# A change to a kernel

A Trainium2 kernel in raw Bass. Each change is traced through the code before it is run; then its result is given, and at the end why.

## The inputs

From the reference program:

~~~python
kernel_name = 'mk_recurrent_d2_jaxref_r4_3d0aa8'
~~~

The reference program's inputs, by name, type and shape:

~~~text
L0_attn_x: float32 [4, 2048, 256]
L0_attn_Ws: float32 [16, 256]
L0_attn_bs: float32 [16]
L0_attn_Wi: float32 [16, 256]
L0_attn_bi: float32 [16]
L0_attn_Wo: float32 [256, 16]
L0_attn_bo: float32 [256]
L0_attn_Wg: float32 [256, 256]
L0_attn_bg: float32 [256]
L0_attn_ln_w: float32 [256]
L0_attn_ln_b: float32 [256]
L0_attn_A: float32 [16, 16]
L0_ffn_Win: float32 [256, 64]
L0_ffn_bin_: float32 [64]
L0_ffn_W1: float32 [64, 16]
L0_ffn_b1: float32 [64, 16]
L0_ffn_W2: float32 [64, 16]
L0_ffn_b2: float32 [64]
L0_ffn_Wout: float32 [64, 256]
L0_ffn_bout: float32 [256]
L1_attn_Wq: float32 [256, 256]
L1_attn_bq: float32 [256]
L1_attn_Wk: float32 [256, 256]
L1_attn_bk: float32 [256]
L1_attn_Wv: float32 [256, 256]
L1_attn_bv: float32 [256]
L1_ffn_wg: float32 [256, 8]
L1_ffn_w1: float32 [8, 256, 1024]
L1_ffn_b1: float32 [8, 1024]
L1_ffn_w2: float32 [8, 1024, 256]
L1_ffn_b2: float32 [8, 256]
~~~

## The kernel

This version passes the check below. Parts that the changes do not touch are left out, as marked.

~~~python
from contextlib import ExitStack
import concourse.bass as bass
from concourse import mybir
P = 128
B, S, D = 4, 2048, 256
KD = D // P
N = B * S
NT = S // P
M, INNER = 64, 16
NR = INNER // 2
NS = 16
GRP = 32
# ... lines 13 to 16 left out
BANK = 512
H, DK = 16, 16
E, TOPK = 8, 2
HID = 1024
HT = HID // P
CAP = TOPK * N // E
NG = N // P
BLK = 4
GRPS = CAP // (BLK * P)
# ... lines 26 to 33 left out
I32 = mybir.dt.int32
F16 = mybir.dt.float16
BF16 = mybir.dt.bfloat16
ALU = mybir.AluOpType
ACT = mybir.ActivationFunctionType
AX = mybir.AxisListType
C_ID, C_UP, C_ONE, C_IOTA, C_P, C_SAT, C_E = 0, P, 2 * P, 3 * P, 4 * P, 4 * P + 1, 4 * P + 2
C_G = C_E + E
C_ALL = C_G + TOPK * NG
def constants():
    import numpy as np
    c = np.zeros((P, C_ALL), np.float32)
    c[:, C_ID:C_ID + P] = np.eye(P)
    c[:, C_UP:C_UP + P] = np.triu(np.ones((P, P)), 1)
    c[:, C_ONE:C_ONE + P] = 1
    c[:, C_IOTA:C_IOTA + P] = np.arange(P)
    c[:, C_P] = np.arange(P) + 1
    c[NS::GRP, C_SAT] = SAT
    c[:, C_E:C_E + E] = np.arange(E)
    c[:, C_G:] = np.arange(TOPK * NG)
    return c
class Shared:
    pass
def program(nc, args):
    v = Shared()
# ... lines 59 to 65 stand in the diff
            return at.enter_context(nc.sbuf_tensor(name, shape, dt))
        v.sem = lambda name: stack.enter_context(nc.semaphore(name))
        v.x_in = v.sem("x_in")
        v.cst = sb("cst", [P, C_ALL])
        v.ident = v.cst[:, C_ID:C_ID + P]
        v.ones = v.cst[:, C_ONE:C_ONE + P]
        v.iota = v.cst[:, C_IOTA:C_IOTA + P]
        v.prod_st = sb("prod_st", [P, NT, B * D])
        v.x_st = sb("x_st", [P, NT, B * D])
# ... lines 75 to 94 left out
        v.woa = sb("woa", [P, D], at=early)
        v.bout3 = sb("bout3", [P, D], BF16, at=early)
        v.one3 = sb("one3", [P, P], BF16, at=early)
        v.at_blk = sb("at_blk", [P, P], at=early)
        v.u_st = sb("u_st", [P, L, NCH], at=early)
        prepare(nc, v)
        mix(nc, v)
        recur(nc, v)
# ... lines 103 to 112 stand in the diff
            route(nc, v)
            experts(nc, v)
        combine(nc, v)
def prepare(nc, v):
    ident, cst = v.ident, v.cst
    with ExitStack() as c:
        def sb(name, shape, dt=F32):
            return c.enter_context(nc.sbuf_tensor(name, shape, dt))
        def psum(name, shape):
            return c.enter_context(nc.psum_tensor(name, shape, F32))
        sem = v.sem
# ... lines 124 to 189 left out
        with nc.Block() as block:
            @block.gpsimd
            def _(pool):
                for n, t in enumerate((rs, ri, ra, bsi, v.wo_pad)):
                    pool.memset(t[:], 0.0).then_inc(cleared, 1)
                    pool.wait_ge(cleared, n + 1)
            @block.sync
            def _(sp):
                for dst, src in loads:
                    sp.dma_start(dst, src).then_inc(loaded, 16)
                sp.wait_ge(loaded, ALL)
            @block.scalar
            def _(act):
                for b in range(B):
                    act.dma_start(v.x_st[:, :, b * D:(b + 1) * D],
                                  v.x[b].rearrange("(t p) d -> p t d", p=P)).then_inc(v.x_in, 16)
                act.wait_ge(cleared, NCLEAR)
                for dst, src in cleared_loads:
                    act.dma_start(dst, src).then_inc(loaded, 16)
            @block.tensor
            def _(pe):
# ... lines 211 to 223 left out
                pe.transpose(ps[5][:, 0:P], ra[:, :], ident).then_inc(turned, 1)
# ... lines 225 to 228 left out
                pe.transpose(ps[7][:, 0:E * HT], b1r[:, :], ident[0:E * HT, 0:E * HT]).then_inc(turned, 1)
# ... lines 230 to 241 left out
            def _(dve):
# ... lines 243 to 247 left out
                def linked(ins):
                    done[0] += 1
                    ins.then_inc(link, 1)
                    dve.wait_ge(link, done[0])
# ... lines 252 to 313 left out
def pairs(eng, body, first=0):
# ... lines 315 to 329 left out
def mix(nc, v):
    ident = v.ident
    with ExitStack() as c:
        def sb(name, shape, dt=F32):
            return c.enter_context(nc.sbuf_tensor(name, shape, dt))
        def psum(name, shape):
            return c.enter_context(nc.psum_tensor(name, shape, F32))
        sem = v.sem
# ... lines 338 to 358 left out
        passed = sem("a_passed")
# ... lines 360 to 386 left out
        with nc.Block() as block:
            @block.gpsimd
            def _(pool):
# ... lines 390 to 406 left out
                def body(i, u, more, two_more):
                    if more:
                        scales(2 * i + u + 1, 1 - u)
                pairs(pool, body)
            @block.vector
            def _(dve):
                for s in (p_done, y_ready, u_evac):
                    dve.sem_inc(s, 1)
                def measure(t, reused=True):
# ... lines 416 to 421 left out
                    dve.sem_inc(passed, 1)
# ... lines 423 to 433 left out
                def finish(t, u):
# ... lines 435 to 438 left out
                    dve.sem_inc(passed, 1)
# ... lines 440 to 442 left out
                    dve.sem_inc(passed, 1)
# ... lines 444 to 447 left out
                def body(i, u, more, two_more):
                    t = 2 * i + u
                    first = isinstance(i, int) and t == 0
# ... lines 451 to 468 left out
                    dve.sem_inc(passed, 1)
# ... lines 470 to 474 left out
                    dve.sem_inc(passed, 1)
# ... lines 476 to 480 left out
            def _(act):
                act.preload_act_table_set("silu_and_others")
                for s in (gT_ready, sf_ready):
                    act.sem_inc(s, 1)
                def evac(t):
                    act.wait_ge(t_done, t + 1)
                    act.activation(xnT[:, :, :], pT[:, :, :], ACT.Copy).then_inc(t_evac, 1)
                evac(0)
                def body(i, u, more, two_more):
                    t = 2 * i + u
                    act.wait_ge(s_done, t + 1)
                    act.sem_inc(passed, 1)
                    act.activation(s2[:, :], pS[:, :], ACT.Copy).then_inc(s2_ready, 1)
                    for r in range(HALF):
                        act.activation(low[r][:, :], pS[:, :], ACT.Relu, bias=v.bb[:, r:r + 1],
                                       scale=v.w1c[:, r:r + 1]).then_inc(low_ready, 1)
                    act.wait_ge(kan_done, t + 1)
                    act.wait_ge(z_done, t + 1)
                    act.activation(gT[:, :], pGU[:, :], ACT.Identity, bias=v.gconst[:, 0:1]).then_inc(gT_ready, 1)
                    if more:
                        evac(t + 1)
                    act.wait_ge(y_ready, t + 1 + 1)
                    act.sem_inc(passed, 1)
                    act.activation(v.prod_st[:, t, :], v.prod_st[:, t, :], ACT.Tanh, scale=0.5).then_inc(thy_ready, 1)
                    act.wait_ge(z_done, t + 1 + 1)
                    act.wait_ge(p_done, t + 1)
                    act.activation(sf[:, :], pZ[:, :, :].rearrange("p b d -> p (b d)"), ACT.Silu).then_inc(sf_ready, 1)
                pairs(act, body)
            @block.tensor
            def _(pe):
                pe.sem_inc(z_done, 1)
# ... lines 512 to 518 left out
                def body(i, u, more, two_more):
# ... lines 520 to 545 left out
                    pe.transpose(pS[:, 0:P], us[:, :], ident).then_inc(ut_done, 1)
# ... lines 547 to 559 left out
def recur(nc, v):
    with ExitStack() as c:
        sem = v.sem
# ... lines 563 to 575 left out
        zero = c.enter_context(nc.sbuf_tensor("r_zero", [P, 8 * D], F32))
        cleared = sem("r_cleared")
        zeroed = sem("r_zeroed")
        with nc.Block() as block:
            @block.gpsimd
            def _(pool):
                pool.memset(zero[:, :], 0.0).then_inc(cleared, 1)
# ... lines 583 to 593 stand in the diff
                    pe.wait_ge(state, L * n)
                    for q in range(L // STEPS):
                        ins = pe.matmul(pr[:, q * STEPS:(q + 1) * STEPS, :].rearrange("p l c -> p (l c)"), v.ident,
                                        v.u_st[:, q * STEPS:(q + 1) * STEPS, :].rearrange("p l c -> p (l c)"),
                                        start=True, stop=False, skip_group_check=True)
                        if q == 0 and first:
# ... lines 600 to 619 left out
            def _(act):
                def sweep(n):
                    for l in range(L):
                        act.wait_ge(summed, L * n + l + 1)
                        act.activation(v.h_st[:, l, :], pr[:, l, :], ACT.Tanh,
                                       bias=v.u_bias[:, 0:1]).then_inc(state, 1)
                for n in range(SWEEPS - 1):
                    sweep(n)
                act.wait_ge(saved, 1)
                sweep(SWEEPS - 1)
                act.wait_ge(flagged, 1)
                again = act.value_load(flag[0:1, 0:1], min_val=0, max_val=P)
                with act.If(again > 0):
                    with act.Fori(SWEEPS, NCH + 1) as n:
                        sweep(n)
                act.nop()
            @block.vector
            def _(dve):
                dve.wait_ge(state, L * (SWEEPS - 1))
                dve.tensor_copy(ends[:, :], v.h_st[:, L - 1, :]).then_inc(saved, 1)
                dve.wait_ge(saved, 1)
                dve.wait_ge(state, L * SWEEPS)
                dve.tensor_tensor(diff[:, :], v.h_st[:, L - 1, :], ends[:, :], ALU.not_equal).then_inc(compared, 1)
                dve.wait_ge(compared, 1)
                dve.tensor_reduce(differs[:, :], diff[:, :], AX.X, ALU.max).then_inc(compared, 1)
                dve.wait_ge(counted, 1)
                dve.tensor_copy(flag[0:1, 0:1], pf[0:1, 0:1]).then_inc(flagged, 1)
def attend(nc, v):
    ident = v.ident
# ... lines 649 to 651 left out
    with ExitStack() as c:
        def sb(name, shape, dt=F32):
            return c.enter_context(nc.sbuf_tensor(name, shape, dt))
        def psum(name, shape):
            return c.enter_context(nc.psum_tensor(name, shape, F32))
        sem = v.sem
# ... lines 658 to 685 left out
        passed = sem("c_passed")
# ... lines 687 to 719 left out
        with nc.Block() as block:
            @block.sync
            def _(sp):
                for s in xn_out:
                    sp.sem_inc(s, 16)
                rows = v.xn3_dram.rearrange("(b t p) d -> t p b d", b=B, p=P)
                with sp.Fori(0, NT // 2) as i:
                    for u in range(2):
                        t = 2 * i + u
                        sp.wait_ge(xn_ready, t + 1)
                        sp.dma_start(rows[t], xn[u][:, :, :]).then_inc(xn_out[u], 16)
                for u in range(2):
                    sp.wait_ge(xn_out[u], 16 * NT // 2 + 16)
            @block.gpsimd
            def _(pool):
                pool.sem_inc(pv_step, PV + 1)
# ... lines 736 to 738 left out
                def scale(t):
# ... lines 740 to 745 left out
                def body(i, u, left):
# ... lines 747 to 749 left out
                    for j in range(B):
# ... lines 751 to 755 left out
                        if n:
                            pool.wait_ge(pv_step, steps_through(t - 1) + n)
                            pool.sem_inc(passed, 1)
# ... lines 759 to 761 left out
                        if j:
                            pool.wait_ge(pv_step, steps_through(t - 1) + n)
                            pool.sem_inc(passed, 1)
# ... lines 765 to 770 left out
            def _(dve):
                dve.memset(sc[:, :, :, :], -1e30).then_inc(masked, 1)
                def layer0(t):
# ... lines 774 to 779 left out
                    dve.sem_inc(passed, 1)
# ... lines 781 to 784 left out
                    dve.sem_inc(passed, 1)
# ... lines 786 to 856 left out
            def _(act):
                for s in (l_evac, v_evac):
                    act.sem_inc(s, 1)
                def states(t, u, reused=True):
                    if reused:
                        act.wait_ge(o_done, t - 1)
                        act.sem_inc(passed, 1)
                    act.activation(hs[u][:, :, :], v.h_st[:, :, bass.ts(t, CPT)].rearrange("p l c -> p c l"),
                                   ACT.Copy).then_inc(hs_ready, 1)
                def take(dst, src, done, evac, t):
                    act.wait_ge(done, t + 1)
                    act.activation(dst[:, :, :], src[:, :, :], ACT.Copy).then_inc(evac, 1)
# ... lines 869 to 873 left out
                def take_v(t, u, reused=True):
# ... lines 875 to 878 left out
                    act.sem_inc(passed, 1)
                    act.activation(v.logit_st[:, :, t, :], pL[:, 0:B * E].rearrange("p (b e) -> p b e", e=E),
                                   ACT.Copy).then_inc(l_evac, 1)
# ... lines 882 to 889 left out
                def body(i, u, left):
                    t = 2 * i + u
                    if left >= 3:
                        states(t + 3, 1 - u)
                    act.wait_ge(ex_in, t + 1)
                    act.activation(ex[:, :, :, :], ex[:, :, :, :], ACT.Exp).then_inc(ex_out, 1)
                    if left >= 1:
                        take_v(t + 1, 1 - u)
                    if left >= 2:
                        take(xnT, pT, t_done, t_evac, t + 2)
                        take_qk(t + 2, u)
                tiles(act, body)
            @block.tensor
            def _(pe):
# ... lines 904 to 922 left out
                def body(i, u, left):
                    t = 2 * i + u
                    pe.wait_ge(t_evac, t + 1)
                    for n, (dst, done) in enumerate(((pY, q_done), (pX, k_done), (pY, v_done))):
                        if n == 0:
                            pe.wait_ge(v_evac, t + 1)
                        if n == 1:
                            pe.wait_ge(op_ready, t + 2 if left >= 1 else t + 1)
# ... lines 931 to 953 left out
def route(nc, v):
    W = NG * E
    K2 = TOPK * NG
    with ExitStack() as c:
        def sb(name, shape, dt=F32):
            return c.enter_context(nc.sbuf_tensor(name, shape, dt))
        sem = v.sem
# ... lines 961 to 964 left out
        first = sb("d_first", [P, TOPK, NG])
        total = sb("d_total", [P, E, K2])
        before = sb("d_before", [P, E, K2])
        pos = sb("d_pos", [P, TOPK, NG, E])
        loc = sb("d_loc", [P, K2])
        valid = sb("d_valid", [P, K2])
        loci = sb("d_loci", [P, K2], I32)
        lo_i = sb("d_lo_i", [P, K2], I32)
        hi_i = sb("d_hi_i", [P, K2], I32)
        lo = sb("d_lo", [P, K2])
        hi = sb("d_hi", [P, K2])
        gates = v.gates
        iota = sb("d_iota", [P, P], F16)
        dl = sb("d_dl", [P, NG])
        ee = sb("d_ee", [P, NG])
        ep = sb("d_ep", [P, NG])
        NB = 4
        ohl = [sb(f"d_ohl{n}", [P, NB, P], F16) for n in range(2)]
        off = [sb(f"d_off{n}", [P, NB, P]) for n in range(2)]
        val = [sb(f"d_val{n}", [P, 2, P], F16) for n in range(NB)]
        token = sb("d_token", [P, P])
        tab = sb("d_tab", [P, 2, P])
        empty = sb("d_empty", [P, P])
        t1 = sb("d_t1", [P, P])
        t2 = sb("d_t2", [P, P])
        zero = sb("d_zero", [P, 2 * P])
        ident16 = sb("d_ident", [P, P], F16)
        zero16 = sb("d_zero16", [P, 2 * P], F16)
# ... lines 993 to 998 stand in the diff
        counts = sem("d_counts")
        e_in = sem("d_e_in")
        e_out = sem("d_e_out")
        one_ready = sem("d_one_ready")
        one_used = [sem(f"d_one_used{n}") for n in range(NB)]
# ... lines 1004 to 1009 left out
        expert = v.cst[:, C_E:C_E + E].unsqueeze(1).broadcast_to([P, NG, E])
        def each(ap):
            return ap.unsqueeze(2).broadcast_to([P, NG, E])
        with nc.Block() as block:
            @block.sync
            def _(sp):
                sp.dma_start(v.raw[:, 0, :].rearrange("p (k h) -> p k h", k=KD),
# ... lines 1017 to 1022 stand in the diff
                def linked(ins):
                    done[0] += 1
                    ins.then_inc(link, 1)
                    dve.wait_ge(link, done[0])
                dve.memset(zero16[:, :], 0.0)
# ... lines 1028 to 1034 stand in the diff
                    linked(dve.tensor_reduce(best[:, k, :], src, AX.X, ALU.max))
                    linked(dve.tensor_tensor(eq[:, :, :], src, each(best[:, k, :]), ALU.is_equal))
                    linked(dve.scalar_tensor_tensor(eq[:, :, :], expert, float(-E), eq[:, :, :], ALU.add, ALU.mult))
                    linked(dve.tensor_reduce(first[:, k, :], eq[:, :, :], AX.X, ALU.min))
                    linked(dve.tensor_scalar(first[:, k, :], first[:, k, :], float(E), None, ALU.add))
                    ins = dve.tensor_tensor(hot[:, k, :, :], expert, each(first[:, k, :]), ALU.is_equal)
                    ins.then_inc(hot_ready, 1)
                    dve.wait_ge(hot_ready, k + 1)
                    if k == 0:
                        linked(dve.scalar_tensor_tensor(lg2[:, :, :], hot[:, 0, :, :], -1e30, lg, ALU.mult, ALU.add))
                dve.tensor_tensor(dl[:, :], best[:, 1, :], best[:, 0, :], ALU.subtract).then_inc(e_in, 1)
# ... lines 1046 to 1052 stand in the diff
                                           ptot[:, k, :].rearrange("p (g e) -> p e g", e=E)))
                for e in range(E):
                    linked(dve.tensor_tensor_scan(before[:, e, :], total[:, e, :], zero[:, 0:K2], 0.0,
                                                  ALU.add, ALU.add))
                linked(dve.tensor_tensor(before[:, :, :], before[:, :, :], total[:, :, :], ALU.subtract))
                for k in range(TOPK):
                    linked(dve.tensor_tensor(pos[:, k, :, :], pin[:, k, :].rearrange("p (g e) -> p g e", e=E),
                                             before[:, :, k * NG:(k + 1) * NG].rearrange("p e g -> p g e"), ALU.add))
# ... lines 1061 to 1068 left out
                dve.sem_inc(lo_ready, 1)
# ... lines 1070 to 1073 left out
                with dve.Fori(0, K2 // NB) as i:
                    for u in range(NB):
                        n = NB * i + u
                        dve.wait_ge(one_used[u], i + 2)
                        dve.wait_ge(link, done[0])
                        dve.tensor_scalar(val[u][:, 0, :], iota[:, :], hi[:, bass.ds(n, 1)],
# ... lines 1080 to 1095 stand in the diff
                with pool.Fori(0, K2 // NB // 2) as i:
                    for m in range(2):
                        for u in range(NB):
                            pool.wait_ge(one_used[u], 2 * i + m + 1)
                        pool.sem_inc(passed, 1)
                        pool.tensor_tensor(off[m][:, :, :], v.iota.unsqueeze(1).broadcast_to([P, NB, P]),
                                           lo[:, bass.ts(2 * i + m, NB)].unsqueeze(2).broadcast_to([P, NB, P]),
                                           ALU.subtract).then_inc(off_ready, 1)
            @block.scalar
            def _(act):
                act.wait_ge(e_in, 1)
                act.activation(ee[:, :], dl[:, :], ACT.Exp).then_inc(e_out, 1)
                with act.Fori(0, K2 // NB // 2) as i:
                    for m in range(2):
                        act.wait_ge(off_ready, 2 * i + m + 1)
                        act.activation(off[m][:, :, :], off[m][:, :, :], ACT.Square).then_inc(squared, 1)
                        act.wait_ge(squared, 2 * i + m + 1)
                        act.activation(ohl[m][:, :, :], off[m][:, :, :], ACT.Relu, scale=-1.0,
                                       bias=v.ones[:, 0:1]).then_inc(ohl_ready, 1)
            @block.tensor
            def _(pe):
                for s in one_used:
                    pe.sem_inc(s, 2)
                for k in range(TOPK):
                    pe.wait_ge(hot_ready, k + 1)
# ... lines 1121 to 1126 stand in the diff
                    for m in range(2):
                        pe.wait_ge(ohl_ready, 2 * i + m + 1)
                        for u in range(NB):
                            pe.wait_ge(one_ready, NB * (2 * i + m) + u + 1)
                            pe.matmul(ptab[:, 0:2 * P], ohl[m][:, u, :], val[u][:, :, :].rearrange("p a b -> p (a b)"),
                                      start=False, stop=False, skip_group_check=True).then_inc(one_used[u], 1)
                pe.matmul(ptab[:, 0:2 * P], ident16[:, :], zero16[:, :], start=False, stop=True,
                          skip_group_check=True).then_inc(table, 1)
def experts(nc, v):
    with ExitStack() as c:
        def sb(name, shape, dt=F32):
            return c.enter_context(nc.sbuf_tensor(name, shape, dt))
        def psum(name, shape):
            return c.enter_context(nc.psum_tensor(name, shape, F32))
        sem = v.sem
# ... lines 1142 to 1152 left out
        power = sb("e_power", [P, 3], I32)
        scale = [sb(f"e_scale{n}", [P, 3], I32) for n in range(2)]
        h_scale = [sb(f"e_h_scale{n}", [P, 1]) for n in range(2)]
        y_scale = [sb(f"e_y_scale{n}", [P, 1]) for n in range(2)]
        b1c = [sb(f"e_b1c{n}", [P, HT]) for n in range(2)]
# ... lines 1158 to 1163 stand in the diff
        h_all = [sb(f"e_h_all{n}", [P, W]) for n in range(2)]
        h_hi = sb("e_h_hi", [P, HT, W], F16)
        h_lo = sb("e_h_lo", [P, HT, W], F16)
        yo = [sb(f"e_yo{n}", [P, BLK, D]) for n in range(2)]
        pT = psum("e_pT", [P, KD, BANK])
        NPH = 4
        pH = [psum(f"e_pH{n}", [P, BANK]) for n in range(NPH)]
        pY = psum("e_pY", [P, BLK, D])
        passed = sem("e_passed")
# ... lines 1173 to 1190 left out
        h_ready = sem("e_h_ready")
        odd_ready = sem("e_odd_ready")
        h_lo_ready = sem("e_h_lo_ready")
# ... lines 1194 to 1199 stand in the diff
            with eng.Fori(0, E // 2) as ep:
                for eu in range(2):
                    for g in range(GRPS):
                        e = 2 * ep + eu
                        body(e, eu, g, GRPS * e + g)
        with nc.Block() as block:
            @block.sync
            def _(sp):
                w1_v = v.ew1.rearrange("e (k p) h -> e p k h", p=P)
                w2_v = v.ew2.rearrange("e (t p) d -> e p t d", p=P)
                def load_w1(e):
                    sp.dma_start(raw[:, 0, :].rearrange("p (k h) -> p k h", k=KD), w1_v[e]).then_inc(w1_in, 16)
                def load_w2(e):
                    sp.dma_start(raw[:, 1, :].rearrange("p (t d) -> p t d", t=HT), w2_v[e]).then_inc(w2_in, 16)
                def follow(e, source):
                    sp.wait_ge(w1_hi_ready, e + 1)
                    sp.wait_ge(w1_lo_ready, e + 1)
                    load_w1(source)
                    sp.wait_ge(w2_hi_ready, HT * (e + 1))
                    sp.wait_ge(w2_lo_ready, HT * (e + 1))
                    load_w2(source)
                sp.dma_start(b2b[1], v.eb2[1].partition_broadcast(P)).then_inc(b2_in[1], 16)
                with sp.Fori(0, E // 2 - 1) as ep:
                    for eu in range(2):
                        e = 2 * ep + eu
                        follow(e, e + 1)
                        sp.wait_ge(yb_ready, GRPS * (e + 1) + 1)
                        sp.dma_start(b2b[eu], v.eb2[e + 2].partition_broadcast(P)).then_inc(b2_in[eu], 16)
                follow(E - 2, E - 1)
                follow(E - 1, E - 1)
                sp.wait_ge(w1_in, 16 * (E + 1))
                sp.wait_ge(w2_in, 16 * (E + 1))
            @block.gpsimd
            def _(pool):
                pool.dma_start(b2b[0], v.eb2[0].partition_broadcast(P)).then_inc(y_out[1], 16)
                def gather(n, u):
                    pool.wait_ge(icols, n + 1)
                    pool.sem_inc(passed, 1)
                    for q in range(BLK):
# ... lines 1239 to 1258 stand in the diff
                dve.sem_inc(yb_ready, 1)
                dve.sem_inc(b2_in[0], 16)
                def take_icol(n, u):
# ... lines 1262 to 1267 stand in the diff
                    dve.sem_inc(passed, 1)
                    dve.tensor_copy(b1c[eu][:, :], v.b1t[:, bass.ts(e, HT)]).then_inc(step, 1)
# ... lines 1270 to 1279 left out
                def scales(e, eu):
                    dve.wait_ge(most_spread, e + 1)
                    dve.sem_inc(passed, 1)
# ... lines 1283 to 1303 left out
                    dve.sem_inc(scales_ready, 1)
# ... lines 1305 to 1315 left out
                def x_lower(n):
                    dve.wait_ge(x_hi_ready, n + 1)
                    dve.sem_inc(passed, 1)
# ... lines 1319 to 1328 left out
                def body(e, eu, g, n):
                    u = g % 2
                    for h in range(HT):
                        dve.wait_ge(h_ready, HT * n + h + 1 + 1)
                        if h % 2:
                            dve.sem_inc(passed, 1)
# ... lines 1335 to 1350 left out
                    if u == 0:
                        dve.wait_ge(y_out[1], 8 * BLK * n + 16)
                    else:
                        dve.wait_ge(y_out[0], 8 * BLK * (n + 1))
                    take_dcol(n + 1, 1 - u)
                    dve.wait_ge(y_done, n + 1)
                    if g == 0:
                        dve.wait_ge(b2_in[eu], 8 * (e - eu) + 16)
# ... lines 1359 to 1364 stand in the diff
                act.sem_inc(h_ready, 1)
                def upper_w1(e, eu):
                    act.wait_ge(scales_ready, e + 1)
                    act.sem_inc(passed, 1)
                    act.activation(w1_hi[:, :, :].rearrange("p k h -> p (k h)"), raw[:, 0, :], ACT.Copy,
                                   scale=scale[eu][:, 0:1].bitcast(F32)).then_inc(w1_hi_ready, 1)
                def upper_w2(eu, h):
                    act.activation(w2_hi[:, h, :], raw[:, 1, h * D:(h + 1) * D], ACT.Copy,
                                   scale=scale[eu][:, 1:2].bitcast(F32)).then_inc(w2_hi_ready, 1)
                def x_upper(n):
                    act.wait_ge(t_done, n + 1)
                    act.activation(x_hi[:, :, :], pT[:, :, :], ACT.Copy, scale=X_SCALE).then_inc(x_hi_ready, 1)
                upper_w1(0, 0)
                x_upper(0)
                def body(e, eu, g, n):
                    u = g % 2
                    for h in range(HT):
                        act.wait_ge(h_done, HT * n + h + 1)
                        act.wait_ge(h_lo_ready, HT * n + max(h - 1, 0) + 1)
                        for dst in (h_all[h % 2][:, :], h_hi[:, h, :])[0:2 - h % 2]:
                            last = act.activation(dst, pH[h % NPH][:, :], ACT.Relu, bias=b1c[eu][:, h:h + 1],
                                                  scale=h_scale[eu][:, 0:1])
                        last.then_inc(h_ready, 1)
                        if g == 0:
                            upper_w2(eu, h)
                    x_upper(n + 1)
                    if g == GRPS - 1:
                        upper_w1(e + 1, 1 - eu)
                groups(act, body)
            @block.tensor
            def _(pe):
                def turn(u, uses):
                    pe.wait_ge(x_in[u], 16 * BLK * uses)
# ... lines 1398 to 1401 left out
                def turn_most(e):
                    pe.wait_ge(most_ready, e + 1)
                    pe.transpose(pT[0:3, 0, 0:P], most[:, :], v.ident).then_inc(most_turned, 1)
# ... lines 1405 to 1411 left out
                def body(e, eu, g, n):
                    u = g % 2
                    if g == 0:
                        pe.wait_ge(w1_lo_ready, e + 1)
                        pe.sem_inc(passed, 1)
                    pe.wait_ge(x_lo_ready, n + 1)
                    for h in range(HT):
                        pe.wait_ge(h_ready, HT * n + max(h - NPH + 1, 0) + 1)
                        rows = slice(h * P, (h + 1) * P)
# ... lines 1421 to 1433 left out
                    pe.wait_ge(yb_ready, n + 1)
                    for q in range(BLK):
                        cols = slice(q * P, (q + 1) * P)
                        for h in range(HT):
                            if q == 0:
                                if g == 0:
                                    pe.wait_ge(w2_lo_ready, HT * e + h + 1)
                                    pe.sem_inc(passed, 1)
# ... lines 1442 to 1451 left out
def combine(nc, v):
    with ExitStack() as c:
        def sb(name, shape, dt=F32):
            return c.enter_context(nc.sbuf_tensor(name, shape, dt))
        sem = v.sem
# ... lines 1457 to 1467 stand in the diff
        o_out = [sem(f"f_o_out{n}") for n in range(NB)]
        def rounds(eng, body):
            with eng.Fori(0, NT // NB - 1) as i:
                for n in range(NB):
                    body(i, n, NB)
            for n in range(NB):
                body(NT // NB - 1, n, NB - 1 - n)
        with nc.Block() as block:
            @block.sync
            def _(sp):
# ... lines 1478 to 1487 stand in the diff
                    t = NB * i + n
                    sp.wait_ge(o_ready, t + 1)
                    sp.dma_start(dst[t], ya[n][:, :].rearrange("p (b d) -> p b d", b=B)).then_inc(o_out[n], 16)
                    if left >= AHEAD:
                        m = (n + AHEAD) % NB
                        sp.wait_ge(o_out[m], 16 * (i + (n + AHEAD) // NB) + 16)
                        load(t + AHEAD, m)
# ... lines 1495 to 1518 stand in the diff
            @block.gpsimd
            def _(pool):
                def body(i, n, left):
                    t = NB * i + n
                    pool.wait_ge(sg_ready, t + 1)
# ... lines 1524 to 1554 stand in the diff
    from concourse.bass_utils import run_bass_kernel_spmd
    nc = bacc.Bacc("TRN2", target_bir_lowering=False, num_devices=1)
    order = ["L0_attn_x", "L0_attn_Ws", "L0_attn_bs", "L0_attn_Wi", "L0_attn_bi", "L0_attn_Wo", "L0_attn_bo",
# ... lines 1558 to 1570 left out
~~~

## The check

Each version is built for the chip and then run in the instruction-level simulator with its race detector on. The run must end, and the outputs must be finite and agree with the reference within bounds. A version can fail by a data race, a semaphore race, a deadlock, NaN or inf, wrong values, a read of memory that it has not written, or a refusal by the build. The simulator fills memory that was never written with NaN and refuses most reads of bytes that still belong to an earlier tile.

## Change 1, to the kernel above

~~~diff
--- before.py
+++ after.py
@@ -59,7 +59,8 @@
     (v.consts, v.x, v.Ws, v.bs, v.Wi, v.bi, v.Wo, v.bo, v.Wg, v.bg, v.ln_w, v.ln_b, v.A, v.Win, v.bin_, v.W1, v.b1,
      v.W2, v.b2, v.Wout, v.bout, v.Wq, v.bq, v.Wk, v.bk, v.Wv, v.bv, v.wg, v.ew1, v.eb1, v.ew2, v.eb2, v.out) = args
     v.xn3_dram = nc.dram_tensor("xn3_rows", [N, D], F32, kind="Internal").ap()
-    v.y_dram = nc.dram_tensor("expert_rows", [TOPK * N, D], F32, kind="Internal").ap()
+    v.y_dram = nc.dram_tensor("expert_sums", [N + P, D], F32, kind="Internal").ap()
+    v.gate_dram = nc.dram_tensor("gate_rows", [TOPK * N, 1], F32, kind="Internal").ap()
     stack = ExitStack()
     with stack:
         def sb(name, shape, dt=F32, at=stack):
@@ -103,10 +104,11 @@
         early.close()
         attend(nc, v)
         front.close()
-        v.gates = sb("gates", [P, TOPK, NG])
         with ExitStack() as back:
+            v.gates = sb("gates", [P, TOPK, NG], at=back)
             v.idx = sb("idx", [P, E * CAP // P + 2 * BLK], I32, at=back)
             v.dst = sb("dst", [P, E * CAP // P + 2 * BLK], I32, at=back)
+            v.gid = sb("gid", [P, E * CAP // P + 2 * BLK], I32, at=back)
             v.raw = sb("raw", [P, 2, KD * HID], at=back)
             v.w1_in = v.sem("w1_in")
             v.w2_in = v.sem("w2_in")
@@ -583,11 +585,12 @@
             @block.sync
             def _(sp):
                 sp.wait_ge(cleared, 1)
-                parts = TOPK * N // (P * 8)
+                parts = N // (P * 8)
                 for n in range(parts):
                     rows = slice(n * P * 8, (n + 1) * P * 8)
                     sp.dma_start(v.y_dram[rows, :].rearrange("(p r) d -> p (r d)", p=P), zero[:, :]).then_inc(zeroed, 16)
-                sp.wait_ge(zeroed, 16 * parts)
+                sp.dma_start(v.y_dram[N:N + P, :], zero[:, 0:D]).then_inc(zeroed, 16)
+                sp.wait_ge(zeroed, 16 * (parts + 1))
             @block.tensor
             def _(pe):
                 def sweep(n, first=False):
@@ -993,6 +996,12 @@
         pin = c.enter_context(nc.psum_tensor("d_pin", [P, TOPK, BANK], F32))
         ptot = c.enter_context(nc.psum_tensor("d_ptot", [P, TOPK, BANK], F32))
         ptab = c.enter_context(nc.psum_tensor("d_ptab", [P, BANK], F32))
+        pgate = c.enter_context(nc.psum_tensor("d_pgate", [P, BANK], F32))
+        gate_rows = sb("d_gate_rows", [P, P])
+        gates_ready = sem("d_gates_ready")
+        gates_turned = sem("d_gates_turned")
+        gates_taken = sem("d_gates_taken")
+        gates_out = sem("d_gates_out")
         passed = sem("d_passed")
         link = sem("d_link")
         hot_ready = sem("d_hot_ready")
@@ -1017,6 +1026,9 @@
                              v.ew1[0].rearrange("(k p) h -> p k h", p=P)).then_inc(v.w1_in, 16)
                 sp.dma_start(v.raw[:, 1, :].rearrange("p (t d) -> p t d", t=HT),
                              v.ew2[0].rearrange("(t p) d -> p t d", p=P)).then_inc(v.w2_in, 16)
+                sp.wait_ge(gates_taken, 1)
+                sp.dma_start(v.gate_dram.rearrange("(n p) o -> n (p o)", p=P), gate_rows[:, :]).then_inc(gates_out, 16)
+                sp.wait_ge(gates_out, 16)
             @block.vector
             def _(dve):
                 done = [0]
@@ -1028,7 +1040,7 @@
                 dve.tensor_copy(iota[:, :], v.iota)
                 dve.tensor_copy(ident16[:, :], v.ident)
                 linked(dve.memset(zero[:, :], 0.0))
-                for t in (v.idx, v.dst):
+                for t in (v.idx, v.dst, v.gid):
                     dve.memset(t[:, E * CAP // P:], 0)
                 for k in range(TOPK):
                     src = lg if k == 0 else lg2[:, :, :]
@@ -1046,7 +1058,7 @@
                 dve.wait_ge(e_out, 1)
                 linked(dve.tensor_scalar(ep[:, :], ee[:, :], 1.0, None, ALU.add))
                 linked(dve.reciprocal(gates[:, 0, :], ep[:, :]))
-                linked(dve.tensor_tensor(gates[:, 1, :], ee[:, :], gates[:, 0, :], ALU.mult))
+                dve.tensor_tensor(gates[:, 1, :], ee[:, :], gates[:, 0, :], ALU.mult).then_inc(gates_ready, 1)
                 dve.wait_ge(counts, 2)
                 for k in range(TOPK):
                     linked(dve.tensor_copy(total[:, :, k * NG:(k + 1) * NG],
@@ -1080,16 +1092,20 @@
                                           v.cst[:, bass.ds(C_G + n, 1)], ALU.is_equal, ALU.mult)
                         dve.tensor_scalar(val[u][:, 1, :], iota[:, :], hi[:, bass.ds(n, 1)],
                                           v.cst[:, C_P:C_P + 1], ALU.is_equal, ALU.mult).then_inc(one_ready, 1)
+                dve.wait_ge(gates_turned, 1)
+                dve.tensor_copy(gate_rows[:, :], pgate[:, 0:P]).then_inc(gates_taken, 1)
                 dve.wait_ge(table, 1)
                 linked(dve.tensor_copy(tab[:, :, :], ptab[:, 0:2 * P].rearrange("p (a b) -> p a b", a=2)))
                 linked(dve.scalar_tensor_tensor(token[:, :], tab[:, 0, :], float(P), tab[:, 1, :], ALU.mult, ALU.add))
-                linked(dve.tensor_scalar(empty[:, :], token[:, :], 0.0, None, ALU.is_equal))
-                linked(dve.scalar_tensor_tensor(t1[:, :], empty[:, :], float(TOPK * N + 1), token[:, :],
-                                                ALU.mult, ALU.add))
-                dve.tensor_scalar(v.dst[:, 0:P], t1[:, :], -1.0, None, ALU.add)
+                dve.tensor_scalar(v.gid[:, 0:P], token[:, :], -1.0, 0.0, ALU.add, ALU.max)
+                linked(dve.tensor_scalar(empty[:, :], token[:, :], 0.0, float(N - 1), ALU.is_equal, ALU.mult))
+                linked(dve.tensor_scalar(t1[:, :], token[:, :], 0.0, v.cst[:, C_P:C_P + 1], ALU.is_equal, ALU.mult))
+                linked(dve.tensor_tensor(empty[:, :], empty[:, :], t1[:, :], ALU.add))
                 linked(dve.tensor_scalar(t2[:, :], token[:, :], float(N), float(-N), ALU.is_gt, ALU.mult))
                 linked(dve.scalar_tensor_tensor(t2[:, :], t2[:, :], -1.0, token[:, :], ALU.add, ALU.add))
-                linked(dve.tensor_scalar(v.idx[:, 0:P], t2[:, :], 0.0, None, ALU.max))
+                linked(dve.tensor_scalar(t2[:, :], t2[:, :], 0.0, None, ALU.max))
+                dve.tensor_copy(v.idx[:, 0:P], t2[:, :])
+                linked(dve.tensor_tensor(v.dst[:, 0:P], t2[:, :], empty[:, :], ALU.add))
             @block.gpsimd
             def _(pool):
                 pool.wait_ge(lo_ready, 1)
@@ -1121,6 +1137,8 @@
                     oh = hot[:, k, :, :].rearrange("p g e -> p (g e)")
                     pe.matmul(pin[:, k, :], v.cst[:, C_UP:C_UP + P], oh, start=True, stop=True)
                     pe.matmul(ptot[:, k, :], v.ones, oh, start=True, stop=True).then_inc(counts, 1)
+                pe.wait_ge(gates_ready, 1)
+                pe.transpose(pgate[:, 0:P], gates[:, :, :].rearrange("p k g -> p (k g)"), v.ident).then_inc(gates_turned, 1)
                 pe.wait_ge(link, 1)
                 pe.matmul(ptab[:, 0:2 * P], ident16[:, :], zero16[:, :], start=True, stop=False, skip_group_check=True)
                 with pe.Fori(0, K2 // NB // 2) as i:
@@ -1158,6 +1176,8 @@
         b2b = [v.logit_st[:, :, :, :].rearrange("p b t e -> p (b t e)")[:, n * D:(n + 1) * D] for n in range(2)]
         icol = [sb(f"e_icol{n}", [P, BLK], I32) for n in range(2)]
         dcol = [sb(f"e_dcol{n}", [P, BLK], I32) for n in range(2)]
+        gcol = [sb(f"e_gcol{n}", [P, BLK], I32) for n in range(2)]
+        gate = [sb(f"e_gate{n}", [P, BLK]) for n in range(2)]
         xg = [sb(f"e_xg{n}", [P, BLK, D]) for n in range(2)]
         x_hi = sb("e_x_hi", [P, KD, W], F16)
         x_lo = sb("e_x_lo", [P, KD, W], F16)
@@ -1194,6 +1214,9 @@
         y_done = sem("e_y_done")
         yb_ready = sem("e_yb_ready")
         y_out = [sem(f"e_y_out{n}") for n in range(2)]
+        gcols = sem("e_gcols")
+        gate_in = [sem(f"e_gate_in{n}") for n in range(2)]
+        weighted = sem("e_weighted")
         NGR = E * GRPS
         STEPS = 8
         def groups(eng, body):
@@ -1239,20 +1262,36 @@
                         pool.indirect_dma_start(xg[u][:, q, :], None, v.xn3_dram,
                                                 bass.IndirectOffsetOnAxis(icol[u][:, q:q + 1], axis=0),
                                                 bounds_check=N - 1, oob_is_err=False).then_inc(x_in[u], 16)
+                def gather_gates(n, u):
+                    pool.wait_ge(gcols, n + 1)
+                    pool.sem_inc(passed, 1)
+                    for q in range(BLK):
+                        pool.indirect_dma_start(gate[u][:, q:q + 1], None, v.gate_dram,
+                                                bass.IndirectOffsetOnAxis(gcol[u][:, q:q + 1], axis=0),
+                                                bounds_check=TOPK * N - 1, oob_is_err=False).then_inc(gate_in[u], 16)
                 for u in range(2):
                     gather(u, u)
-                with pool.Fori(0, NGR // 2) as i:
-                    for u in range(2):
-                        gather(2 * i + u + 2, u)
-                        pool.wait_ge(yb_ready, 2 * i + u + 1 + 1)
+                gather_gates(0, 0)
+                with pool.Fori(0, E) as e:
+                    for g in range(GRPS):
+                        u = g % 2
+                        n = GRPS * e + g
+                        gather(n + 2, u)
+                        gather_gates(n + 1, 1 - u)
+                        pool.wait_ge(weighted, n + 1)
                         pool.sem_inc(passed, 1)
                         for q in range(BLK):
                             pool.indirect_dma_start(
                                 v.y_dram, bass.IndirectOffsetOnAxis(dcol[u][:, q:q + 1], axis=0), yo[u][:, q, :], None,
-                                bounds_check=TOPK * N - 1, oob_is_err=False).then_inc(y_out[u], 16)
+                                bounds_check=N + P - 1, oob_is_err=True, compute_op=ALU.add).then_inc(y_out[u], 16)
+                        if g == GRPS - 1:
+                            for m in range(2):
+                                pool.wait_ge(y_out[m], 8 * BLK * GRPS * (e + 1) + 16 * m)
                 for u in range(2):
                     pool.wait_ge(y_out[u], 16 * BLK * NGR // 2 + 16 * u)
                     pool.wait_ge(x_in[u], 16 * BLK * (NGR // 2 + 1))
+                pool.wait_ge(gate_in[0], 16 * BLK * (NGR // 2 + 1))
+                pool.wait_ge(gate_in[1], 16 * BLK * NGR // 2)
             @block.vector
             def _(dve):
                 dve.sem_inc(h_lo_ready, 1)
@@ -1262,6 +1301,7 @@
                     dve.tensor_copy(icol[u][:, :], v.idx[:, bass.ts(n, BLK)]).then_inc(icols, 1)
                 def take_dcol(n, u):
                     dve.tensor_copy(dcol[u][:, :], v.dst[:, bass.ts(n, BLK)])
+                    dve.tensor_copy(gcol[u][:, :], v.gid[:, bass.ts(n, BLK)]).then_inc(gcols, 1)
                 def largest(e, eu):
                     dve.wait_ge(w1_in, 16 * (e + 1))
                     dve.wait_ge(w2_in, 16 * (e + 1))
@@ -1359,6 +1399,11 @@
                     dve.scalar_tensor_tensor(yo[u][:, :, :], pY[:, :, :], y_scale[eu][:, 0:1],
                                              b2b[eu].unsqueeze(1).broadcast_to([P, BLK, D]),
                                              ALU.mult, ALU.add).then_inc(yb_ready, 1)
+                    dve.wait_ge(gate_in[u], 8 * BLK * (n - u) + 16 * BLK)
+                    dve.wait_ge(yb_ready, n + 2)
+                    dve.tensor_tensor(yo[u][:, :, :], yo[u][:, :, :],
+                                      gate[u][:, :].unsqueeze(2).broadcast_to([P, BLK, D]),
+                                      ALU.mult).then_inc(weighted, 1)
                 groups(dve, body)
             @block.scalar
             def _(act):
@@ -1457,11 +1502,8 @@
         NB = 8
         AHEAD = 6
         ya = [sb(f"f_ya{n}", [P, B * D]) for n in range(NB)]
-        yb = [sb(f"f_yb{n}", [P, B * D]) for n in range(NB)]
         y_in = [sem(f"f_y_in{n}") for n in range(NB)]
         passed = sem("f_passed")
-        first_ready = sem("f_first_ready")
-        sum_ready = sem("f_sum_ready")
         silu_ready = sem("f_silu_ready")
         sg_ready = sem("f_sg_ready")
         o_ready = sem("f_o_ready")
@@ -1478,10 +1520,9 @@
                 for n in range(NB):
                     sp.sem_inc(o_out[n], 16)
                 dst = v.out.rearrange("b (t p) d -> t p b d", p=P)
-                rows = v.y_dram.rearrange("(k b t p) d -> t k p b d", k=TOPK, b=B, p=P)
+                rows = v.y_dram[0:N, :].rearrange("(b t p) d -> t p b d", b=B, p=P)
                 def load(t, n):
-                    for k, y in enumerate((ya[n], yb[n])):
-                        sp.dma_start(y[:, :].rearrange("p (b d) -> p b d", b=B), rows[t, k]).then_inc(y_in[n], 16)
+                    sp.dma_start(ya[n][:, :].rearrange("p (b d) -> p b d", b=B), rows[t]).then_inc(y_in[n], 16)
                 for n in range(AHEAD):
                     load(n, n)
                 def body(i, n, left):
@@ -1495,24 +1536,17 @@
                 rounds(sp, body)
                 for n in range(NB):
                     sp.wait_ge(o_out[n], 16 * (NT // NB) + 16)
+            @block.scalar
+            def _(act):
+                def body(i, n, left):
+                    act.wait_ge(y_in[n], 16 * (i + 1))
+                    act.sem_inc(passed, 1)
+                    act.activation(ya[n][:, :], ya[n][:, :], ACT.Silu).then_inc(silu_ready, 1)
+                rounds(act, body)
             @block.vector
             def _(dve):
-                def add(i, n):
-                    t = NB * i + n
-                    dve.wait_ge(y_in[n], 32 * (i + 1))
-                    dve.wait_ge(first_ready, t + 1)
-                    for b in range(B):
-                        cols = slice(b * D, (b + 1) * D)
-                        last = dve.scalar_tensor_tensor(ya[n][:, cols], yb[n][:, cols],
-                                                        v.gates[:, 1, bass.ds(b * NT + t, 1)], ya[n][:, cols],
-                                                        ALU.mult, ALU.add)
-                    last.then_inc(sum_ready, 1)
-                add(0, 0)
-                add(0, 1)
                 def body(i, n, left):
                     t = NB * i + n
-                    if left >= 2:
-                        add(i + (n + 2) // NB, (n + 2) % NB)
                     dve.wait_ge(silu_ready, t + 1)
                     dve.tensor_tensor(ya[n][:, :], ya[n][:, :], v.prod_st[:, t, :], ALU.mult).then_inc(sg_ready, 1)
                 rounds(dve, body)
@@ -1524,31 +1558,6 @@
                     pool.sem_inc(passed, 1)
                     pool.tensor_tensor(ya[n][:, :], ya[n][:, :], v.x_st[:, t, :], ALU.add).then_inc(o_ready, 1)
                 rounds(pool, body)
-            @block.scalar
-            def _(act):
-                def silu(t, n):
-                    act.wait_ge(sum_ready, t + 1)
-                    act.activation(ya[n][:, :], ya[n][:, :], ACT.Silu).then_inc(silu_ready, 1)
-                def first(i, n):
-                    t = NB * i + n
-                    act.wait_ge(y_in[n], 32 * (i + 1))
-                    act.sem_inc(passed, 1)
-                    for b in range(B):
-                        cols = slice(b * D, (b + 1) * D)
-                        last = act.activation(ya[n][:, cols], ya[n][:, cols], ACT.Copy,
-                                              scale=v.gates[:, 0, bass.ds(b * NT + t, 1)])
-                    last.then_inc(first_ready, 1)
-                first(0, 0)
-                first(0, 1)
-                first(0, 2)
-                silu(0, 0)
-                def body(i, n, left):
-                    t = NB * i + n
-                    if left >= 3:
-                        first(i + (n + 3) // NB, (n + 3) % NB)
-                    if left >= 1:
-                        silu(t + 1, (n + 1) % NB)
-                rounds(act, body)
 def kernel(**inputs):
     import numpy as np
     import concourse.bacc as bacc
~~~

### Trace

1. Hunks in order.
- `y_dram` becomes [N + P, D], and `gate_dram` [TOPK*N, 1] is new.
- `v.gates` moves to `back`, and `v.gid` is added.
- `recur` zeroes N rows in 8 parts, plus P more rows.
- `route` gains `pgate`, `gate_rows` and four semaphores, a transpose, a copy and a store. The `dst` arithmetic changes.
- `experts` gains `gcol`, `gate`, `gcols`, `gate_in` and `weighted`. The scatter becomes an accumulate with a per-expert wait, and a gate multiply follows.
- `combine` loses `yb`, `first_ready`, `sum_ready` and the gate scaling. Silu reads the loaded tile directly.

2. Zeroing. N = 8192, so `parts` = 8 and each part covers 1024 rows. The ninth transfer covers rows 8192..8319 from `zero[:, 0:D]`. The wait is 16*9 = 144, which matches nine increments. All rows later accumulated into are written first.

3. Gate table. `gates` is [128, 2, 64]; flattened, column n = k*64+g. The transpose puts n on partitions and p on the free axis. The store view `"(n p) o -> n (p o)"` gives row n*128+p. `token` is `tab0*P + tab1` = n*128 + p + 1, so `gid` = token-1 names that row. Does the first half of `gates` reach the PE complete? The reciprocal is `linked`, so DVE has waited for it before the multiply that raises `gates_ready`. DVE copies `pgate` after `gates_turned`, and SP stores after `gates_taken` and waits for 16. The chain is closed.

4. Could the PE block in `route`? PE waits `gates_ready` after both `counts` increments. DVE reaches the gates after `hot_ready` and `e_out`; ACT needs only `e_in`. DVE's later `counts` wait is already served. No cycle. The transpose is fp32 into an fp32 bank, and the DVE copy has one PSUM input. `d_pin`, `d_ptot`, `d_ptab` and `d_pgate` total six banks.

5. `dst` arithmetic. For token = 0: `empty` = 8191, `t1` = p+1, their sum 8192+p; `t2` = max(-1, 0) = 0, so dst = N+p. For token = 8192: `is_gt` is 0, and idx = 8191. For 8193: t2 = -8192-1+8193 = 0. Each dependent operation is behind `linked`; the unlinked `gid` and `idx` copies only read. Every dst is at most 8319, within `bounds_check=N + P - 1`.

6. Gate gathers by hand, with GRPS = 4 and NGR = 32. Before the loop, group 0 goes to slot 0. Trip n issues group n+1 to slot 1-u, waiting `gcols` >= n+2, which DVE's `take_dcol(n + 1, 1 - u)` raises in body n. The initial `take_dcol` call is in lines left out. DVE waits `32*(n - u) + 64`: n=0 gives 64, n=1 gives 64, n=2 gives 128, n=31 gives 1024. Slot 0 receives groups 0,2,..,32, which is 17*64 = 1088, and slot 1 receives 16*64 = 1024. Both final waits agree.

7. Is `gate[1-u]` overwritten while read? Its reader was the multiply of group n-1, and the pool passed `weighted` >= n in the trip before. Is `gcol[1-u]` overwritten during the gather of n-1? DVE waited `gate_in` for n-1 in body n-1. `dcol` is covered by the existing `y_out` wait. `yo[u]` is rewritten in body n, after body n-1 waited for scatter n-2. The in-place multiply waits `yb_ready` n+2, counting the initial increment. All are closed.

8. Deadlock around the expert-end wait? At g = 3 the pool waits `y_out[0]` >= 128*(e+1) and `y_out[1]` >= 128*(e+1)+16. Two groups of 64 per slot per expert arrive, and the 16 is the early `b2b[0]` load. The gate gather for the next group was issued before that wait, so DVE is not starved by it. The placement of `take_icol` is in lines left out.

9. Accumulate collisions on real rows. A token may go to two experts, so two adds hit one row; the expert-end wait orders those. Within one expert a token occurs once, because the two choices differ. Real rows are safe.

10. Accumulate collisions on spare rows. Inside one scatter of column q the 128 partitions name N+0..N+127, so there is no repeat. Across columns of one expert the row is the same N+p. An expert owns CAP/P = 16 columns. Take 1800 filled places: column 14 starts at 1792, so its partitions 8..127 and all of column 15 are empty. Both columns lie in group 3, q = 2 and q = 3, and are issued back to back:
`for q in range(BLK): pool.indirect_dma_start(... compute_op=ALU.add).then_inc(y_out[u], 16)`.
No wait stands between them. Both read and write rows N+8..N+127.

11. Does the queue order them? The Trainium skill's DMA page says DMAs through the same engine or queue are not ordered, and that an accumulating DMA beside another access of the same bytes can lose a write unless the earlier semaphore is waited for. Nothing here does that. Before the change, empty places were at TOPK*N, above `bounds_check=TOPK*N - 1`, and were skipped. The overlap is therefore new. It needs an expert with more than 128 empty places. CAP equals the mean load exactly, so a shortfall of about 6 percent suffices, which a learned-style router over 8192 tokens readily gives.

12. Does the collision harm values? `combine` reads `v.y_dram[0:N, :]` only. The spare rows are never read, so the result stays right; the fault is an unordered access alone.

13. `combine`. One load per slot raises 16, and ACT waits 16*(i+1). Silu, the DVE multiply, the pool add and the store chain through `silu_ready`, `sg_ready` and `o_ready`. Removed semaphores have no remaining waiter. `v.gates` is not used after `back` closes.

14. Weighing. Values, counts and deadlock checks hold. The one fault is the pair of in-flight accumulates onto the same spare rows N+p within an expert, which nothing orders. It depends on the router's imbalance and on the detector following indirect addresses. The forecast is a data race on `y_dram`, with a pass the near alternative.

Verdict before the run: it fails with a data race (chance of passing: 47 in 100).

### Result

The version failed with a data race.

~~~text
RaceCondition: Single-core race (core 0)
READ(expert_sums) without proper synchronization with prior op WRITE(expert_sums) that updates e_y_out1 to 368, but this READ only waited on e_y_out1 >= 336. Both are SDMA packets (numbered per (queue, engine) ring, over the whole run, in the order their producers registered them): prior is packet #154 on SWDGE queue 0 (qPoolDynamic) engine 8; current is packet #155 on SWDGE queue 0 (qPoolDynamic) engine 8: same ring (engine 8), but no packet from #154 up to (not including) #155 carries DMB, and a bit on the later packet itself orders nothing before it. Remedy: DMB on the earlier packet (or on [cut]
Prior Instruction I-3423 :  PL DMACopy out=[dt.float32@expert_sums_set:[[256, 8320], [1, 256]]] in=[dt.float32@e_yo1_set+256:[[1024, 128], [1, 256]], dt.int32@e_dcol1_set+1:[[4, 128], [1, 1]], R[Pool_val_8319_3421]] queue=qPoolDynamic mode=Copy oob_is_err=True cce_op=AluOpType.add single_packet=False ant_dge_precooked=False  update:S[e_y_out1]+=16
Current Instruction I-3426 :  PL DMACopy out=[dt.float32@expert_sums_set:[[256, 8320], [1, 256]]] in=[dt.float32@e_yo1_set+512:[[1024, 128], [1, 256]], dt.int32@e_dcol1_set+2:[[4, 128], [1, 1]], R[Pool_val_8319_3424]] queue=qPoolDynamic mode=Copy oob_is_err=True cce_op=AluOpType.add single_packet=False ant_dge_precooked=False  update:S[e_y_out1]+=16
~~~

## Trying a fix

Step 10 found it. On `e_y_out1`, 368 = 16 + 22 * 16, the second scatter of group 11: expert 2, columns 13 and 14 (`e_dcol1` offsets 1 and 2). The reader's 336 covers only groups through 9. Each column needs its own spare rows. The message's remedy is cut.

~~~diff
--- before.py
+++ after.py
@@ -60,5 +60,5 @@
      v.W2, v.b2, v.Wout, v.bout, v.Wq, v.bq, v.Wk, v.bk, v.Wv, v.bv, v.wg, v.ew1, v.eb1, v.ew2, v.eb2, v.out) = args
     v.xn3_dram = nc.dram_tensor("xn3_rows", [N, D], F32, kind="Internal").ap()
-    v.y_dram = nc.dram_tensor("expert_sums", [N + P, D], F32, kind="Internal").ap()
+    v.y_dram = nc.dram_tensor("expert_sums", [N + CAP, D], F32, kind="Internal").ap()
     v.gate_dram = nc.dram_tensor("gate_rows", [TOPK * N, 1], F32, kind="Internal").ap()
     stack = ExitStack()
@@ -586,10 +586,9 @@
             def _(sp):
                 sp.wait_ge(cleared, 1)
-                parts = N // (P * 8)
+                parts = (N + CAP) // (P * 8)
                 for n in range(parts):
                     rows = slice(n * P * 8, (n + 1) * P * 8)
                     sp.dma_start(v.y_dram[rows, :].rearrange("(p r) d -> p (r d)", p=P), zero[:, :]).then_inc(zeroed, 16)
-                sp.dma_start(v.y_dram[N:N + P, :], zero[:, 0:D]).then_inc(zeroed, 16)
-                sp.wait_ge(zeroed, 16 * (parts + 1))
+                sp.wait_ge(zeroed, 16 * parts)
             @block.tensor
             def _(pe):
@@ -1099,7 +1098,9 @@
                 linked(dve.scalar_tensor_tensor(token[:, :], tab[:, 0, :], float(P), tab[:, 1, :], ALU.mult, ALU.add))
                 dve.tensor_scalar(v.gid[:, 0:P], token[:, :], -1.0, 0.0, ALU.add, ALU.max)
-                linked(dve.tensor_scalar(empty[:, :], token[:, :], 0.0, float(N - 1), ALU.is_equal, ALU.mult))
-                linked(dve.tensor_scalar(t1[:, :], token[:, :], 0.0, v.cst[:, C_P:C_P + 1], ALU.is_equal, ALU.mult))
-                linked(dve.tensor_tensor(empty[:, :], empty[:, :], t1[:, :], ALU.add))
+                linked(dve.tensor_scalar(empty[:, :], token[:, :], 0.0, None, ALU.is_equal))
+                linked(dve.tensor_scalar(t1[:, :].rearrange("p (e c) -> p e c", e=E),
+                                         v.iota[:, 0:CAP // P].unsqueeze(1).broadcast_to([P, E, CAP // P]),
+                                         float(P), v.cst[:, C_P:C_P + 1], ALU.mult, ALU.add))
+                linked(dve.scalar_tensor_tensor(empty[:, :], t1[:, :], float(N - 1), empty[:, :], ALU.add, ALU.mult))
                 linked(dve.tensor_scalar(t2[:, :], token[:, :], float(N), float(-N), ALU.is_gt, ALU.mult))
                 linked(dve.scalar_tensor_tensor(t2[:, :], t2[:, :], -1.0, token[:, :], ALU.add, ALU.add))
@@ -1284,5 +1285,5 @@
                             pool.indirect_dma_start(
                                 v.y_dram, bass.IndirectOffsetOnAxis(dcol[u][:, q:q + 1], axis=0), yo[u][:, q, :], None,
-                                bounds_check=N + P - 1, oob_is_err=True, compute_op=ALU.add).then_inc(y_out[u], 16)
+                                bounds_check=N + CAP - 1, oob_is_err=True, compute_op=ALU.add).then_inc(y_out[u], 16)
                         if g == GRPS - 1:
                             for m in range(2):
~~~

An empty place in column c now names row N + 128 * (c mod 16) + p, so no two scatters of one expert share a row; the expert-end wait orders experts. The largest row is 10239, inside the new bound, and ten parts of 1024 rows zero all 10240, with a wait of 160. The new risks are the broadcast view in `tensor_scalar` and faults in `combine`, which the stopped run had not reached. Both look small. Chance of passing: 86 in 100.

The patched version passed the check.

The run confirms that giving each column of an expert its own spare rows removes the race, and that the broadcast view in `tensor_scalar` builds and `combine` gives right values; the patched version was not run on a chip. The patch cures the fault and adds no wait. It gives up only memory and zeroing: 2048 spare rows in place of 128. The printed code shows no other scatter to mend.

## Why change 1 failed

The deciding rule is the one step 11 takes from the Trainium skill's DMA page. Within one ring a later packet's read is not ordered after an earlier packet's write, and an accumulate reads its destination before it writes it. Before the change the scatter was a plain copy that skipped its empty places, so these lines needed no order.

Only the checker objects: on a chip an addition may be lost, but `combine` reads `v.y_dram[0:N, :]`, never the spare rows. Not run there.

The trace in hindsight. The forecast was right, and by the true cause: steps 10 and 11 decided it. Step 10's 1800-place example gave q = 2 and q = 3 where the message has q = 1 and q = 2; it was offered only as an example. Step 5 is false in "the unlinked `gid` and `idx` copies only read": they also write `v.gid` and `v.idx`, though nothing in the verdict hangs on it. Step 12 is false in "The spare rows are never read": each accumulate reads its destination, and the reported access is such a READ; only `combine` leaves them unread. The threshold recounts: 129 empty places of 2048 is 6.3 percent. Step 11's router imbalance was a guess, and the result settles it. Step 6's initial `take_dcol` and step 8's `take_icol` rested on left-out lines.

To carry over. When a scatter accumulates, check that no other accumulate or write in flight beside it touches the same rows, spare rows included, or wait on the earlier DMA's semaphore between them. One ring does not order them, even where nobody reads the result.
